# A change to a kernel

A Trainium2 kernel in Tile for eight cores. Each change is traced through the code before it is run; then its result is given, and at the end why.

## The inputs

From the reference program:

~~~python
kernel_name = 'mk_hybrid_d1_jaxref_r8_ab27fc'
~~~

The reference program's inputs, by name, type and shape, before any split over the cores:

~~~text
L0_attn_a_x: bfloat16 [8, 512, 128]
L0_attn_a_W_in: bfloat16 [128, 256]
L0_attn_a_b_in: bfloat16 [256]
L0_attn_a_W_gate: bfloat16 [128, 256]
L0_attn_a_b_gate: bfloat16 [256]
L0_attn_a_conv_w: bfloat16 [256, 1, 4]
L0_attn_a_conv_b: bfloat16 [256]
L0_attn_a_A_log: bfloat16 [256, 16]
L0_attn_a_D_skip: bfloat16 [256]
L0_attn_a_W_delta: bfloat16 [256, 256]
L0_attn_a_b_delta: bfloat16 [256]
L0_attn_a_W_B: bfloat16 [256, 16]
L0_attn_a_W_C: bfloat16 [256, 16]
L0_attn_a_W_out: bfloat16 [256, 128]
L0_attn_a_b_out: bfloat16 [128]
L0_attn_b_w_qkv: bfloat16 [128, 384]
L0_attn_b_b_qkv: bfloat16 [384]
L0_attn_b_w_out: bfloat16 [128, 128]
L0_attn_b_b_out: bfloat16 [128]
L0_ffn_wg: bfloat16 [8, 128]
L0_ffn_bg: bfloat16 [8]
L0_ffn_Wgate: bfloat16 [8, 512, 128]
L0_ffn_Wup: bfloat16 [8, 512, 128]
L0_ffn_Wdown: bfloat16 [8, 128, 512]
~~~

## The kernel

This version passes the check below.

~~~python
from contextlib import ExitStack
import numpy as np
import ml_dtypes
from concourse import mybir
F32, BF, HF = mybir.dt.float32, mybir.dt.bfloat16, mybir.dt.float16
AF = mybir.ActivationFunctionType
OP = mybir.AluOpType
AX = mybir.AxisListType
NEG = -1e30
SCALE = 8 ** -0.5
LIMIT = 60.0
def input_shard_spec():
    every = (("core_a", "core_b", "hbm"), None, None)
    return {k: every for k in ("L0_attn_a_x", "L0_ffn_Wgate", "L0_ffn_Wup", "L0_ffn_Wdown")}
def _consts():
    eye = np.eye(128)
    j = np.arange(128)[:, None]
    i = np.arange(256)[None, :] - 64
    inside = (np.abs(i - j) <= 64) & (j % 32 != 0)
    win = np.where(inside, 0.0, NEG)
    bd = np.kron(np.eye(8), np.ones((16, 1)))
    sel = np.kron(np.ones((4, 1)), np.kron(np.eye(4), np.ones((8, 1))))
    hsel = np.kron(np.eye(16), np.ones((8, 1)))
    onehot = np.zeros((128, 16, 128))
    onehot[np.arange(16), np.arange(16)] = 1
    sthot = np.zeros((128, 2, 128))
    for t in range(2):
        for hh in range(8):
            sthot[8 * t + hh, t, 16 * hh : 16 * hh + 16] = 1
    full = np.zeros((128, 4, 512))
    for b in range(4):
        qi = np.arange(128)[:, None] + 128 * b
        kj = np.arange(512)[None, :]
        full[:, b] = np.where((kj % 32 == 0) | (np.abs(qi - kj) <= 64), 0.0, NEG)
    edge = np.concatenate([inside[:64, :128], inside[64:, 128:]], axis=0)
    near = [eye, bd, sel, hsel, np.where(inside, 1.0, 0.0), np.where(edge, 1.0, 0.0)]
    far = [onehot.reshape(128, 2048), sthot.reshape(128, 256), full.reshape(128, 2048), win, np.where(edge, 0.0, NEG)]
    return [np.concatenate(t, axis=1).astype(ml_dtypes.bfloat16) for t in (near, far)]
def kernel(tc, ins, outs):
    nc = tc.nc
    I = {k[3:]: v for k, v in ins.items()}
    V, S, G, T, SY = nc.vector, nc.scalar, nc.gpsimd, nc.tensor, nc.sync
    EN = mybir.EngineType
    near_np, far_np = _consts()
    near_d = nc.inline_tensor(near_np, name="near")
    far_d = nc.inline_tensor(far_np, name="far")
    with (
        tc.sbuf_pool(name="w", bufs=1) as wp,
        tc.sbuf_pool(name="t", bufs=2) as tp,
        tc.psum_pool(name="ps", bufs=2) as pp,
        tc.psum_pool(name="pw", bufs=3) as pq_,
    ):
        def ps(shape=(128, 512), dt=F32):
            return pp.tile(list(shape), dt, name="ps", tag="ps")
        def pw(shape=(128, 2, 512), dt=F32):
            return pq_.tile(list(shape), dt, name="pw", tag="pw")
        def col(h):
            return slice(256 * h, 256 * h + 256)
        neghalf = wp.tile([128, 2], F32, name="neghalf")
        G.memset(neghalf[:], -0.5)
        xz = [wp.tile([128, 516], HF, name=f"xz{k}") for k in range(2)]
        for z in xz:
            G.memset(z[:, 0:4], 0.0)
        dAs = [wp.tile([128, 2, 512], F32, name=f"dA{k}") for k in range(4)]
        for d in dAs:
            G.memset(d[:, :, 0:1], 0.0)
        zero = wp.tile([128, 512], BF, name="zero")
        V.memset(zero[:], 0.0)
        ones = wp.tile([1, 128], BF, name="ones")
        V.memset(ones[:], 1.0)
        warm = wp.tile([1, 2], F32, name="warm")
        V.memset(warm[:], 0.0)
        x0 = wp.tile([128, 4, 128], BF, name="x0")
        for b, eng in ((0, SY), (2, S)):
            eng.dma_start(out=x0[:, b : b + 2, :], in_=I["attn_a_x"][0, 128 * b : 128 * b + 256, :].rearrange("(p b) d -> p b d", b=2))
        alog = wp.tile([128, 2, 16], BF, name="alog")
        SY.dma_start(out=alog[:], in_=I["attn_a_A_log"][:, :].rearrange("(k p) n -> p k n", p=128))
        near = wp.tile([128, near_np.shape[1]], BF, name="near")
        SY.dma_start(out=near[:], in_=near_d[:, :])
        cuts = ((0, 128), (128, 136), (136, 140), (140, 156), (156, 412), (412, 540))
        identb, bd, sel, hsel, win01, edge01 = (near[:, a:b] for a, b in cuts)
        convw = wp.tile([128, 2, 4], BF, name="convw")
        G.dma_start(out=convw[:], in_=I["attn_a_conv_w"][:, :, :].rearrange("(k p) o t -> p k (o t)", p=128))
        vrow = wp.tile([10, 128], BF, name="vrow")
        w_in = wp.tile([128, 256], BF, name="w_in")
        w_bc = wp.tile([128, 2, 32], BF, name="w_bc")
        def vload(k, nm, eng):
            eng.dma_start(out=vrow[2 * k : 2 * k + 2, :], in_=I["attn_a_" + nm][:].rearrange("(k p) -> k p", p=128))
        vload(0, "b_in", SY)
        SY.dma_start(out=w_in[:], in_=I["attn_a_W_in"][:, :])
        G.dma_start(out=w_bc[:, :, 0:16], in_=I["attn_a_W_B"][:, :].rearrange("(k p) n -> p k n", p=128))
        G.dma_start(out=w_bc[:, :, 16:32], in_=I["attn_a_W_C"][:, :].rearrange("(k p) n -> p k n", p=128))
        vload(2, "b_gate", SY)
        vload(4, "D_skip", SY)
        w_delta = wp.tile([128, 2, 256], BF, name="w_delta")
        SY.dma_start(out=w_delta[:], in_=I["attn_a_W_delta"][:, :].rearrange("(k p) n -> p k n", p=128))
        raw = wp.tile([128, 3, 4, 128], BF, name="raw")
        for m, nm in enumerate(("ffn_Wgate", "ffn_Wup")):
            SY.dma_start(out=raw[:, m, :, :], in_=I[nm][0, :, :].rearrange("(k p) d -> p k d", p=128))
        SY.dma_start(out=raw[:, 2, :, :].rearrange("p k h -> p (k h)"), in_=I["ffn_Wdown"][0, :, :])
        w_gate = wp.tile([128, 256], BF, name="w_gate")
        row = wp.tile([1, 392], BF, name="row")
        vrow2 = wp.tile([10, 128], BF, name="vrow2")
        ba_out, bb_out, bv_row, bg_row = row[:, 0:128], row[:, 128:256], row[:, 256:384], row[:, 384:392]
        w_out = wp.tile([128, 2, 128], BF, name="w_out")
        w_qkv = wp.tile([128, 384], BF, name="w_qkv")
        w_o = wp.tile([128, 128], BF, name="w_o")
        far = wp.tile([128, far_np.shape[1]], BF, name="far")
        onehot = far[0:16, 0:2048].rearrange("p (h k) -> p h k", h=16)
        sthot = far[0:16, 2048:2304].rearrange("p (t k) -> p t k", t=2)
        maskfull = far[:, 2304:4352].rearrange("p (b k) -> p b k", b=4)
        win, edge = far[:, 4352:4608], far[:, 4608:4736]
        def late_loads():
            SY.dma_start(out=w_gate[:], in_=I["attn_a_W_gate"][:, :])
            SY.dma_start(out=row[:, 0:128], in_=I["attn_a_b_out"][:].rearrange("(o d) -> o d", o=1))
            SY.dma_start(out=row[:, 128:256], in_=I["attn_b_b_out"][:].rearrange("(o d) -> o d", o=1))
            SY.dma_start(out=row[:, 256:384], in_=I["attn_b_b_qkv"][256:384].rearrange("(o d) -> o d", o=1))
            SY.dma_start(out=row[:, 384:392], in_=I["ffn_bg"][:].rearrange("(o d) -> o d", o=1))
            SY.dma_start(out=vrow2[0:2, :], in_=I["attn_b_b_qkv"][0:256].rearrange("(k p) -> k p", p=128))
            SY.dma_start(out=vrow2[2:10, :], in_=I["ffn_wg"][:, :])
            SY.dma_start(out=w_out[:], in_=I["attn_a_W_out"][:, :].rearrange("(k p) n -> p k n", p=128))
            SY.dma_start(out=w_qkv[:], in_=I["attn_b_w_qkv"][:, :])
            SY.dma_start(out=w_o[:], in_=I["attn_b_w_out"][:, :])
            SY.dma_start(out=far[:], in_=far_d[:, :])
        def keep_warm(n, width=512):
            p = pw()
            for k in range(n):
                T.matmul(p[:, 0, 0:width], zero[:, 0:128], zero[:, 0:width], start=True, stop=True)
        manual = ExitStack()
        manual.enter_context(tc.manual_schedule(engines={EN.PE, EN.Activation, EN.DVE, EN.Pool}))
        def ln_steps(x, xn, h):
            st = tp.tile([128, 2, 6], F32, name="st")
            mv = tp.tile([128, 2, 2], F32, name="mv")
            rs = tp.tile([128, 2], F32, name="rs")
            for b in range(2):
                V.bn_stats(st[:, b, :], x[:, 2 * h + b, :])
            for b in range(2):
                V.bn_aggr(mv[:, b, :], st[:, b, :])
            V.tensor_scalar(out=rs[:], in0=mv[:, :, 1], scalar1=1e-5, scalar2=None, op0=OP.add)
            G.tensor_tensor(out=rs[:], in0=rs[:], in1=neghalf[:, 0:2], op=OP.pow)
            yield
            for b in range(2):
                V.tensor_scalar(
                    out=xn[:, 2 * h + b, :], in0=x[:, 2 * h + b, :], scalar1=mv[:, b, 0:1], scalar2=rs[:, b : b + 1],
                    op0=OP.subtract, op1=OP.mult,
                )
            yield
        def layernorm(x, xn, h):
            for _ in ln_steps(x, xn, h):
                pass
        def alt(h, b):
            return slice(256 * h + b, 256 * h + 256, 2)
        def turn_steps(xn, o, h):
            pt = ps((128, 2, 128), HF)
            for b in range(2):
                T.transpose(pt[:, b, :], xn[:, 2 * h + b, :], identh[:])
            S.copy(o[:, col(h)].rearrange("p (t b) -> p b t", b=2), pt[:])
            yield
        def transposed(xn, o, h):
            for _ in turn_steps(xn, o, h):
                pass
        def steps(*gens):
            for g in gens:
                yield from g
        def finish(g):
            for _ in g:
                pass
        xn0 = wp.tile([128, 4, 128], HF, name="xn0")
        xT = wp.tile([128, 512], HF, name="xT")
        act = wp.tile([128, 2, 512], HF, name="act")
        sg = wp.tile([128, 2, 512], HF, name="sg")
        delta = wp.tile([128, 2, 512], F32, name="delta")
        u = wp.tile([128, 2, 512], HF, name="u")
        uT = wp.tile([128, 2, 4, 128], HF, name="uT")
        Btok = wp.tile([128, 4, 16], F32, name="Btok")
        identh = wp.tile([128, 128], HF, name="identh")
        negA = wp.tile([128, 2, 16], F32, name="negA")
        convf = wp.tile([128, 2, 4], F32, name="convf")
        dgw = wp.tile([128, 2, 5, 128], BF, name="dgw")
        vec = wp.tile([128, 10], F32, name="vec")
        wts = wp.tile([128, 8, 3, 4, 128], BF, name="wts")
        wgt, wut, wdt = (wts[:, :, m, :, :] for m in range(3))
        mine = wp.tile([128, 3, 4, 128], BF, name="mine")
        b_in, conv_b, b_gate, b_delta, d_skip = (vec[:, 2 * k : 2 * k + 2] for k in range(5))
        keep_warm(9)
        S.activation(warm[:, 1:2], warm[:, 0:1], AF.Exp)
        vload(1, "conv_b", S)
        vload(3, "b_delta", S)
        l0, l1 = ln_steps(x0, xn0, 0), ln_steps(x0, xn0, 1)
        next(l0)
        V.tensor_copy(identh[:], identb)
        next(l1)
        S.activation(negA[:], alog[:], AF.Exp)
        S.activation(warm[:, 1:2], warm[:, 0:1], AF.Silu)
        next(l0)
        V.tensor_copy(convf[:], convw[:])
        def tap(eng, dt, k):
            if eng is S:
                S.mul(dgw[:, dt, k, :], identb, convf[:, dt, k : k + 1])
            else:
                eng.tensor_scalar(out=dgw[:, dt, k, :], in0=identb, scalar1=convf[:, dt, k : k + 1], scalar2=None, op0=OP.mult)
        def in_proj(h):
            c = slice(4 + 256 * h, 260 + 256 * h)
            pzs = [ps((128, 256)) if h else pw((128, 256)) for _ in range(2)]
            for dt in range(2):
                T.matmul(pzs[dt][:], w_in[:, 128 * dt : 128 * dt + 128], xT[:, col(h)], start=True, stop=True)
            V.tensor_scalar(out=xz[0][:, c], in0=pzs[0][:], scalar1=b_in[:, 0:1], scalar2=None, op0=OP.add)
            S.activation(xz[1][:, c], pzs[1][:], AF.Identity, bias=b_in[:, 1:2])
        for k in (2, 3):
            tap(G, 1, k)
        next(l1)
        transposed(xn0, xT, 0)
        tap(S, 1, 0)
        p = ps((128, 10), BF)
        T.transpose(p[:], vrow[:], identb[:10, :10])
        V.tensor_copy(vec[:], p[:])
        keep_warm(1, 256)
        for k in range(4):
            tap(V, 0, k)
        in_proj(0)
        transposed(xn0, xT, 1)
        tap(S, 1, 1)
        keep_warm(1, 256)
        def conv(h):
            pc = pw((128, 2, 256))
            for dt in range(2):
                for k in range(4):
                    T.matmul(pc[:, dt, :], dgw[:, dt, k, :], xz[dt][:, 1 + k + 256 * h : 257 + k + 256 * h], start=k == 0, stop=k == 3)
            for dt in range(2):
                S.activation(act[:, dt, col(h)], pc[:, dt, :], AF.Silu, bias=conv_b[:, dt : dt + 1])
        def turn_weights(m):
            pt = ps((128, 4, 128), BF)
            for k in range(4):
                T.transpose(pt[:, k, :], raw[:, m, k, :], identb)
            V.tensor_copy(mine[:, m, :, :], pt[:])
        def in_tokens(h):
            pb = ps((128, 2, 16))
            for b in range(2):
                for k in range(2):
                    T.matmul(pb[:, b, :], act[:, k, 256 * h + 128 * b : 256 * h + 128 * b + 128], w_bc[:, k, 0:16], start=k == 0, stop=k == 1)
            V.tensor_copy(Btok[:, 2 * h : 2 * h + 2, :], pb[:])
        conv(0)
        in_proj(1)
        conv(1)
        V.tensor_scalar(out=negA[:], in0=negA[:], scalar1=-1.0, scalar2=None, op0=OP.mult)
        for dt in range(2):
            V.tensor_scalar(out=dgw[:, dt, 4, :], in0=identb, scalar1=d_skip[:, dt : dt + 1], scalar2=None, op0=OP.mult)
        pd = pw()
        def step_sizes(h):
            for dt in range(2):
                for k in range(2):
                    T.matmul(pd[:, dt, col(h)], w_delta[:, k, 128 * dt : 128 * dt + 128], act[:, k, col(h)], start=k == 0, stop=k == 1)
        step_sizes(0)
        in_tokens(0)
        turn_weights(0)
        turn_weights(1)
        step_sizes(1)
        in_tokens(1)
        pcr = ps((16, 512))
        for k in range(2):
            T.matmul(pcr[:], w_bc[:, k, 16:32], act[:, k, :], start=k == 0, stop=k == 1)
        crow = wp.tile([16, 512], HF, name="crow")
        V.tensor_copy(crow[:], pcr[:])
        cdram = nc.dram_tensor("cdram", (16, 512), HF)
        SY.dma_start(out=cdram[:, :], in_=crow[:])
        cb = wp.tile([128, 16, 512], HF, name="cb")
        for a, b in ((0, 1), (1, 4), (4, 10), (10, 16)):
            SY.dma_start(out=cb[:, a:b, :], in_=cdram[a:b, :].unsqueeze(0).to_broadcast([128, b - a, 512]))
        late_loads()
        dgBs, pBs, hcs = {}, {}, {}
        def prep(n, eng, split=0):
            dgBs[n] = tp.tile([128, 4, 128], HF, name="dgB", bufs=3)
            for b in range(4):
                if eng is S and b >= split:
                    S.mul(dgBs[n][:, b, :], identh[:], Btok[:, b, n : n + 1])
                else:
                    (V if eng is S else eng).tensor_scalar(out=dgBs[n][:, b, :], in0=identh[:], scalar1=Btok[:, b, n : n + 1], scalar2=None, op0=OP.mult)
        for dt in range(2):
            S.activation(delta[:, dt, :], pd[:, dt, :], AF.Softplus, bias=b_delta[:, dt : dt + 1])
        prep(0, G)
        for dt in range(2):
            V.tensor_tensor(out=u[:, dt, :], in0=delta[:, dt, :], in1=act[:, dt, :], op=OP.mult)
        for dt in range(2):
            pu = ps((128, 4, 128), HF)
            for b in range(4):
                T.transpose(pu[:, b, :], u[:, dt, 128 * b : 128 * b + 128], identh[:])
            V.tensor_copy(uT[:, dt, :, :], pu[:])
        prep(1, V)
        turn_weights(2)
        def inputs(n):
            for dt in range(2):
                S.activation(dAs[n % 4][:, dt, 1:512], delta[:, dt, 1:512], AF.Exp, scale=negA[:, dt, n : n + 1])
            if n == 0:
                pBs[n] = [ps(), ps()]
            else:
                p = pw()
                pBs[n] = [p[:, 0, :], p[:, 1, :], p[:].rearrange("p a t -> p (a t)")]
            for dt in range(2):
                for b in range(4):
                    T.matmul(pBs[n][dt][:, 128 * b : 128 * b + 128], uT[:, dt, b, :], dgBs[n][:, b, :], start=True, stop=True)
        def gather(n):
            for dt in range(2):
                T.matmul(yacc[:, dt, :], identh[:], hcs[n][:, dt, :], start=False, stop=n == 15)
        inputs(0)
        yacc = pw()
        for dt in range(2):
            T.matmul(yacc[:, dt, :], dgw[:, dt, 4, :], act[:, dt, :], start=True, stop=False)
        x1 = wp.tile([128, 4, 128], F32, name="x1")
        vec2 = wp.tile([128, 2], F32, name="vec2")
        wgT = wp.tile([128, 8], BF, name="wgT")
        bq, bk = vec2[:, 0:1], vec2[:, 1:2]
        for n in range(16):
            if n + 1 < 16:
                inputs(n + 1)
            else:
                pg = pw()
                for dt in range(2):
                    T.matmul(pg[:, dt, :], w_gate[:, 128 * dt : 128 * dt + 128], xT[:], start=True, stop=True)
                S.activation(warm[:, 1:2], warm[:, 0:1], AF.Silu)
                for dt in range(2):
                    S.activation(sg[:, dt, :], pg[:, dt, :], AF.Silu, bias=b_gate[:, dt : dt + 1])
            if n + 2 < 16:
                prep(n + 2, S, n % 2)
            h = tp.tile([128, 2, 512], HF, name="h", bufs=3)
            if n == 0:
                for dt in range(2):
                    V.tensor_tensor_scan(h[:, dt, :], dAs[0][:, dt, :], pBs[0][dt][:], 0.0, OP.mult, OP.add)
            else:
                V.tensor_tensor_scan(
                    h[:].rearrange("p a t -> p (a t)"), dAs[n % 4][:].rearrange("p a t -> p (a t)"), pBs[n][2], 0.0, OP.mult, OP.add
                )
            hcs[n] = tp.tile([128, 2, 512], HF, name="hc", bufs=3)
            for dt in range(2):
                (G if n < 15 else V).tensor_tensor(out=hcs[n][:, dt, :], in0=h[:, dt, :], in1=cb[:, n, :], op=OP.mult)
            if n > 0:
                gather(n - 1)
            if n == 1:
                with tc.collective(replica_groups=[list(range(8))], shared_outs=[wts[:]], sems=1) as cc:
                    cc.remote_dma_broadcast_einops(
                        wts[:].rearrange("p e m k d -> p e (m k d)"), mine[:].rearrange("p m k d -> p (m k d)"),
                        remote_sem=cc.sems[0], repeat="R p f -> S p R f",
                    )
                    cc.wait_inc(cc.sems[0], 16, acquire=[wts[:]])
            if 11 < n < 15:
                keep_warm(1)
            if n == 6:
                p = ps((128, 10), BF)
                T.transpose(p[:], vrow2[:], identb[:10, :10])
                S.copy(vec2[:], p[:, 0:2])
                S.copy(wgT[:], p[:, 2:10])
        gather(15)
        def bias_rows(po, brow):
            T.matmul(po[:].rearrange("p b d -> p (b d)"), ones[:], brow, start=True, stop=False, skip_group_check=True)
        def scan_out(h):
            c = col(h)
            gated = tp.tile([128, 2, 256], HF, name="gated")
            V.tensor_tensor(out=gated[:], in0=yacc[:, :, c], in1=sg[:, :, c], op=OP.mult)
            yield
            po = ps((128, 2, 128))
            bias_rows(po, ba_out.unsqueeze(1).to_broadcast([1, 2, 128]))
            for b in range(2):
                for k in range(2):
                    T.matmul(po[:, b, :], gated[:, k, alt(0, b)], w_out[:, k, :], start=False, stop=k == 1, skip_group_check=True)
            V.tensor_tensor(out=x1[:, 2 * h : 2 * h + 2, :], in0=po[:], in1=x0[:, 2 * h : 2 * h + 2, :], op=OP.add)
        def ffn_pre(x, h, xTb, wr, xn, split=False):
            yield from ln_steps(x, xn, h)
            yield from turn_steps(xn, xTb, h)
            pl = ps((128, 2, 8))
            for b in range(2):
                T.matmul(pl[:, b, :], xTb[:, alt(h, b)], wgT[:], start=b == 0, stop=False, skip_group_check=True)
                T.matmul(pl[:, b, :], ones[:], bg_row, start=False, stop=True, skip_group_check=True)
            if split:
                yield
            m8 = tp.tile([128, 2, 8], F32, name="m8")
            for b in range(2):
                V.max(m8[:, b, :], pl[:, b, :])
            dm = tp.tile([128, 2, 1], F32, name="dm")
            V.tensor_tensor(out=dm[:], in0=m8[:, :, 0:1], in1=m8[:, :, 1:2], op=OP.subtract)
            th = tp.tile([128, 2, 1], F32, name="th")
            ga = tp.tile([128, 2, 8], F32, name="ga")
            gb = tp.tile([128, 2, 8], F32, name="gb")
            for b in range(2):
                V.tensor_scalar(out=ga[:, b, :], in0=pl[:, b, :], scalar1=m8[:, b, 1:2], scalar2=0.5, op0=OP.is_ge, op1=OP.mult)
                if b == 0:
                    S.activation(th[:], dm[:], AF.Tanh, scale=0.5)
                V.scalar_tensor_tensor(out=gb[:, b, :], in0=pl[:, b, :], scalar=m8[:, b, 0:1], in1=ga[:, b, :], op0=OP.is_ge, op1=OP.subtract)
            yield
            for b in range(2):
                V.scalar_tensor_tensor(
                    out=wr[:, 2 * h + b, :], in0=gb[:, b, :], scalar=th[:, b, :], in1=ga[:, b, :], op0=OP.mult, op1=OP.add
                )
            yield
            pt = ps((8, 2, 128), HF)
            for b in range(2):
                T.transpose(pt[:, b, :], wr[:, 2 * h + b, :], identh[:])
            wT = tp.tile([8, 256], HF, name="wT")
            S.copy(wT[:].rearrange("e (t b) -> e b t", b=2), pt[:])
            SY.dma_start(out=wdram[h][:, :], in_=wT[:])
            for a, b in ((3, 5), (5, 8)):
                SY.dma_start(out=wbs[h][:, a:b, :], in_=wdram[h][a:b, :].unsqueeze(0).to_broadcast([128, b - a, 256]))
            yield
        wdram = [nc.dram_tensor(f"wdram{k}", (8, 256), HF) for k in range(2)]
        wbs = [wp.tile([128, 8, 256], HF, name=f"wb{k}") for k in range(2)]
        def ffn(x, xo, xTb, wr, first, side0, done0, side1, late=iter(()), twice=False):
            pas, xes, pgs, sls, hhs = {}, {}, {}, {}, {}
            def weigh(n):
                h, e = divmod(n, 8)
                xes[n] = tp.tile([128, 256], HF, name="xe", bufs=6)
                if e < 3:
                    pwe = ps((128, 256))
                    for b in range(2):
                        T.matmul(pwe[:, alt(0, b)], wr[:, 2 * h + b, e : e + 1].to_broadcast([128, 128]), identh[:], start=True, stop=True)
                    V.tensor_tensor(out=xes[n][:], in0=pwe[:], in1=xTb[:, col(h)], op=OP.mult)
                else:
                    G.tensor_tensor(out=xes[n][:], in0=wbs[h][:, e, :], in1=xTb[:, col(h)], op=OP.mult)
            def gate(n, now=True):
                h, e = divmod(n, 8)
                pg = pw((128, 4, 256))
                for k in range(4):
                    T.matmul(pg[:, k, :], wgt[:, e, k, :], xTb[:, col(h)], start=True, stop=True)
                pgs[n] = pg
                if now:
                    silu(n)
            def silu(n):
                sls[n] = tp.tile([128, 4, 256], HF, name="sl", bufs=4)
                S.activation(sls[n][:], pgs[n][:], AF.Silu)
            def up(n):
                h, e = divmod(n, 8)
                pu = pw((128, 4, 256))
                for k in range(4):
                    T.matmul(pu[:, k, :], wut[:, e, k, :], xes[n][:], start=True, stop=True)
                hhs[n] = tp.tile([128, 4, 256], HF, name="hh", bufs=3)
                for k in (slice(0, 2), slice(2, 4)) if n == 15 else (slice(0, 4),):
                    V.tensor_tensor(out=hhs[n][:, k, :], in0=pu[:, k, :], in1=sls[n][:, k, :], op=OP.mult)
            def down(n):
                h, e = divmod(n, 8)
                if e == 0:
                    pas[h] = ps((128, 2, 128))
                    bias_rows(pas[h], zero[0:1, 0:256])
                for k in range(4):
                    for b in range(2):
                        T.matmul(
                            pas[h][:, b, :], hhs[n][:, k, alt(0, b)], wdt[:, e, k, :],
                            start=False, stop=(e == 7 and k == 3), skip_group_check=True,
                        )
                if e == 7:
                    V.tensor_tensor(out=xo[:, 2 * h : 2 * h + 2, :], in0=pas[h][:], in1=x[:, 2 * h : 2 * h + 2, :], op=OP.add)
            gate(0, False)
            if twice:
                next(first)
            next(first, None)
            silu(0)
            gate(1)
            next(first, None)
            weigh(0)
            weigh(1)
            finish(first)
            gate(2)
            for n in range(16):
                if twice and n < 5:
                    next(side0, None)
                up(n)
                if n + 3 < 16:
                    gate(n + 3)
                if n == 5:
                    finish(side0)
                if n < 9:
                    weigh(n + 2)
                if 6 < n < 12:
                    weigh(n + 4)
                if n > 0:
                    down(n - 1)
                if n == 8:
                    done0()
                if n < 5:
                    next(side0, None)
                elif n > 7:
                    next(side1, None)
            finish(late)
            down(15)
            finish(side1)
        kst = wp.tile([128, 16, 16], HF, name="kst")
        vaug = wp.tile([128, 4, 16, 9], BF, name="vaug")
        vst = wp.tile([128, 2, 8, 9], BF, name="vst")
        bdf = wp.tile([128, 8], F32, name="bdf")
        self_ = wp.tile([128, 4], F32, name="self_")
        onesf16 = wp.tile([16, 1], F32, name="onesf16")
        xnb = wp.tile([128, 4, 128], HF, name="xnb")
        aT = wp.tile([128, 512], HF, name="aT")
        q = wp.tile([128, 512], HF, name="q")
        kb = wp.tile([128, 512], HF, name="kb")
        kr = wp.tile([128, 4, 512], HF, name="kr")
        sq = wp.tile([128, 2, 512], BF, name="sq")
        def attn_consts():
            G.memset(kst[:], 0.0)
            G.memset(vaug[:, :, :, 8:9], 1.0)
            for t in range(2):
                G.tensor_copy(vst[:, t, :, 8:9], bd.unsqueeze(2))
            G.tensor_copy(bdf[:], bd)
            G.tensor_copy(self_[:], sel)
            G.memset(onesf16[:], 1.0)
        def attn_pre(h):
            c = col(h)
            yield from ln_steps(x2, xnb, h)
            yield from turn_steps(xnb, aT, h)
            pk = ps((128, 256))
            pq = pw((128, 256)) if h else ps((128, 256))
            for m, p in ((1, pk), (0, pq)):
                T.matmul(p[:], w_qkv[:, 128 * m : 128 * m + 128], aT[:, c], start=True, stop=True)
            S.activation(kb[:, c], pk[:], AF.Identity, bias=bk)
            V.tensor_scalar(out=q[:, c], in0=pq[:], scalar1=bq, scalar2=SCALE, op0=OP.add, op1=OP.mult)
            for r in range(4):
                (V if h else G).tensor_scalar(out=kr[:, r, c], in0=kb[:, c], scalar1=self_[:, r : r + 1], scalar2=None, op0=OP.mult)
                if r == 1 and h == 0:
                    yield
            yield
            js = (1,) if h == 0 else (0, 2, 3)
            pv = ps((128, len(js), 128))
            bias_rows(pv, bv_row.unsqueeze(1).to_broadcast([1, len(js), 128]))
            for k, j in enumerate(js):
                for o, a, m in ((0, 128 * j - 64, 128),) if j else ((0, 448, 64), (64, 0, 64)):
                    T.matmul(pv[o : o + m, k, :], aT[:, a : a + m], w_qkv[:, 256:384], start=False, stop=True, skip_group_check=True)
            for k, j in enumerate(js):
                V.tensor_copy(vaug[:, j, :, 0:8], pv[:, k, :].rearrange("p (h i) -> p h i", i=8))
            for g in range(4):
                G.tensor_copy(kst[32 * g : 32 * g + 32, 4 * g : 4 * g + 4, 8 * h : 8 * h + 8], kr[32 * g : 32 * g + 32, :, 256 * h : 256 * h + 256 : 32])
            G.tensor_tensor(out=sq[:, 0, c], in0=q[:, c], in1=q[:, c], op=OP.mult)
            G.tensor_tensor(out=sq[:, 1, c], in0=kb[:, c], in1=kb[:, c], op=OP.mult)
            yield
        def strided_values():
            pvs = ps((128, 128))
            T.matmul(pvs[:], ones[:], bv_row, start=True, stop=False)
            aTst = wp.tile([128, 8, 16], HF, name="aTst")
            G.tensor_copy(aTst[:], aT[:, 0:512:32].unsqueeze(1).to_broadcast([128, 8, 16]))
            T.matmul(pvs[:], aTst[:].rearrange("p a b -> p (a b)"), w_qkv[:, 256:384], start=False, stop=True)
            for t in range(2):
                V.tensor_tensor(
                    out=vst[:, t, :, 0:8],
                    in0=pvs[:, 64 * t : 64 * t + 64].rearrange("p (h i) -> p h i", i=8),
                    in1=bdf[:].unsqueeze(2).to_broadcast([128, 8, 8]),
                    op=OP.mult,
                )
        flag = wp.tile([1, 1], mybir.dt.int32, name="flag")
        def largest():
            mx2 = wp.tile([16, 2], F32, name="mx2")
            for m in range(2):
                pn = ps((16, 512))
                T.matmul(pn[:], hsel, sq[:, m, :], start=True, stop=True)
                V.reduce_max(mx2[:, m : m + 1], pn[:], axis=AX.X)
            big = wp.tile([16, 1], F32, name="big")
            V.tensor_tensor(out=big[:], in0=mx2[:, 0:1], in1=mx2[:, 1:2], op=OP.mult)
            V.tensor_scalar(out=big[:], in0=big[:], scalar1=LIMIT * LIMIT, scalar2=None, op0=OP.is_le)
            yield
            pf = ps((1, 1))
            T.matmul(pf[:], big[:], onesf16[:], start=True, stop=True)
            V.tensor_copy(flag[:], pf[:])
            yield
        on = wp.tile([128, 4, 16, 8], HF, name="on")
        oT = wp.tile([128, 512], HF, name="oT")
        pst = wp.tile([128, 2, 512], BF, name="pst")
        pch = wp.tile([128, 3, 16, 256], BF, name="pch")
        ped = wp.tile([128, 16, 128], BF, name="ped")
        x2 = wp.tile([128, 4, 128], F32, name="x2")
        x3 = wp.tile([128, 4, 128], F32, name="x3")
        xTbs = [wp.tile([128, 512], HF, name=f"xTb{k}") for k in range(2)]
        wrs = [wp.tile([128, 4, 8], HF, name=f"wr{k}") for k in range(2)]
        xns = [wp.tile([128, 4, 128], HF, name=f"xn{k}") for k in range(2)]
        def strided_scores(shift):
            pss = pw()
            for t in range(2):
                T.matmul(pss[:, t, :], kst[:, 8 * t : 8 * t + 8, :].rearrange("p h k -> p (h k)"), q[:], start=True, stop=shift is None, skip_group_check=True)
                if shift is not None:
                    T.matmul(pss[:, t, :], sthot[:, t, :], shift[:], start=False, stop=True, skip_group_check=True)
            S.activation(pst[:], pss[:], AF.Exp)
        def spot(h):
            g, r = divmod(h, 4)
            return 8 * (g // 2) + 4 * (r // 2) + 2 * (g % 2) + r % 2
        def scores(j, w, shift, masked=True):
            pe = pw((128, 2, 2, 256))
            if masked:
                for gi in range(2):
                    T.matmul(
                        pe[:, gi, :, :], identb, win.unsqueeze(1).to_broadcast([128, 2, 256]),
                        start=True, stop=False, skip_group_check=True,
                    )
            a, b = 128 * j - 64, 128 * j - 128
            for ri in range(2):
                r = 2 * (w % 2) + ri
                for gi in range(2):
                    g = 2 * (w // 2) + gi
                    rows = slice(32 * g, 32 * g + 32)
                    T.matmul(
                        pe[:, gi, ri, :], kr[rows, r, a : a + 128], q[rows, b : b + 256],
                        start=not masked, stop=shift is None, skip_group_check=True,
                    )
                    if shift is not None:
                        T.matmul(pe[:, gi, ri, :], onehot[:, 4 * g + r, :], shift[:, b : b + 256], start=False, stop=True, skip_group_check=True)
            S.activation(pch[:, j - 1, 4 * w : 4 * w + 4, :], pe[:].rearrange("p a b t -> p (a b) t"), AF.Exp)
        def mask(j, w):
            p = pch[:, j - 1, 4 * w : 4 * w + 4, :]
            V.tensor_tensor(out=p, in0=p, in1=win01.unsqueeze(1).to_broadcast([128, 4, 256]), op=OP.mult)
        def edge_scores(gg, shift, masked=True):
            pe = pw((128, 8, 128))
            for hf in range(2) if masked else ():
                T.matmul(
                    pe[:, 4 * hf : 4 * hf + 4, :], identb, edge.unsqueeze(1).to_broadcast([128, 4, 128]),
                    start=True, stop=False, skip_group_check=True,
                )
            for k in (0, 4, 1, 5, 2, 6, 3, 7):
                g, r = divmod(8 * gg + k, 4)
                rows = slice(32 * g, 32 * g + 32)
                for o, a, b in ((0, 448, 384), (64, 0, 0)):
                    T.matmul(
                        pe[o : o + 64, k, :], kr[rows, r, a : a + 64], q[rows, b : b + 128],
                        start=not masked, stop=shift is None, skip_group_check=True,
                    )
                    if shift is not None:
                        T.matmul(pe[o : o + 64, k, :], onehot[:, 8 * gg + k, 0:64], shift[:, b : b + 128], start=False, stop=True, skip_group_check=True)
            S.activation(ped[:, 8 * gg : 8 * gg + 8, :], pe[:], AF.Exp)
        def edge_mask(gg):
            p = ped[:, 8 * gg : 8 * gg + 8, :]
            G.tensor_tensor(out=p, in0=p, in1=edge01.unsqueeze(1).to_broadcast([128, 8, 128]), op=OP.mult)
        def values(b):
            pO = ps((128, 16, 9))
            for t in range(2):
                T.matmul(
                    pO[:, 8 * t : 8 * t + 8, :].rearrange("p h i -> p (h i)"), pst[:, t, 128 * b : 128 * b + 128],
                    vst[:, t, :, :].rearrange("p h i -> p (h i)"), start=t == 0, stop=False, skip_group_check=True,
                )
            sides = ((b, 128, slice(64, 128)), (b + 1, 0, slice(0, 64)))
            for j, lo, part in sorted(sides, key=lambda t: t[0] in (0, 4)):
                for h in range(16):
                    if j in (0, 4):
                        pt, v = ped[part, h, :], vaug[part, 0, h, :]
                    else:
                        pt, v = pch[:, j - 1, spot(h), lo : lo + 128], vaug[:, j, h, :]
                    T.matmul(pO[:, h, :], pt, v, start=False, stop=True, skip_group_check=True)
            return pO
        def normalised(b, pO):
            rc = tp.tile([128, 16, 1], F32, name="rc")
            V.reciprocal(rc[:], pO[:, :, 8:9])
            V.tensor_tensor(out=on[:, b, :, :], in0=pO[:, :, 0:8], in1=rc[:].to_broadcast([128, 16, 8]), op=OP.mult)
        def attn_post(h):
            pt = ps((128, 2, 128), HF)
            for b in range(2):
                T.transpose(pt[:, b, :], on[:, 2 * h + b, :, :].rearrange("p h i -> p (h i)"), identh[:])
            V.tensor_copy(oT[:, col(h)], pt[:].rearrange("p b t -> p (b t)"))
            yield
            po = ps((128, 2, 128))
            bias_rows(po, bb_out.unsqueeze(1).to_broadcast([1, 2, 128]))
            for b in range(2):
                T.matmul(po[:, b, :], oT[:, alt(h, b)], w_o[:], start=False, stop=True, skip_group_check=True)
            V.tensor_tensor(out=x3[:, 2 * h : 2 * h + 2, :], in0=po[:], in1=x2[:, 2 * h : 2 * h + 2, :], op=OP.add)
            yield from ffn_pre(x3, h, xTbs[1], wrs[1], xns[1], split=h == 0)
        def first_scores():
            for w in range(2):
                scores(1, w, None, False)
                yield
        def attend():
            pre1 = attn_pre(1)
            next(pre1)
            scores(1, 2, None, False)
            mask(1, 0)
            keep_warm(4)
            next(pre1)
            scores(1, 3, None, False)
            keep_warm(2)
            next(pre1)
            mask(1, 1)
            keep_warm(1)
            next(pre1)
            mask(1, 2)
            edge_scores(0, None)
            edge_scores(1, None)
            finish(pre1)
            scores(2, 0, None)
            mask(1, 3)
            big = largest()
            next(big)
            scores(2, 1, None)
            strided_scores(None)
            scores(2, 2, None)
            strided_values()
            scores(2, 3, None)
            next(big)
            normalised(0, values(0))
            normalised(1, values(1))
            scores(3, 0, None)
            post = attn_post(0)
            next(post)
            scores(3, 1, None)
            next(post)
            scores(3, 2, None)
            scores(3, 3, None)
            keep_warm(2)
            next(post)
            next(post)
            keep_warm(1)
            return post
        def later():
            for b in (2, 3):
                pO = values(b)
                yield
                normalised(b, pO)
                yield
            yield from attn_post(1)
        def attend_shifted():
            shift = true_max()
            strided_scores(shift)
            for gg in range(2):
                edge_scores(gg, shift)
            for j in range(1, 4):
                for w in range(4):
                    scores(j, w, shift)
            for b in range(2):
                normalised(b, values(b))
            post = attn_post(0)
            for _ in range(4):
                next(post)
            return post
        def true_max():
            mx = wp.tile([128, 4, 16], F32, name="mx")
            for b in range(4):
                for g in range(4):
                    for r in range(4):
                        pm = ps()
                        T.matmul(pm[:], identb, maskfull[:, b, :], start=True, stop=False, skip_group_check=True)
                        T.matmul(
                            pm[:], q[32 * g : 32 * g + 32, 128 * b : 128 * b + 128], kr[32 * g : 32 * g + 32, r, :],
                            start=False, stop=True, skip_group_check=True,
                        )
                        V.reduce_max(mx[:, b, 4 * g + r : 4 * g + r + 1], pm[:], axis=AX.X)
            nm = wp.tile([128, 4, 16], BF, name="nm")
            V.tensor_scalar(out=nm[:], in0=mx[:], scalar1=-1.0, scalar2=None, op0=OP.mult)
            pt = ps((16, 4, 128), BF)
            for b in range(4):
                T.transpose(pt[:, b, :], nm[:, b, :], identb)
            shift = wp.tile([16, 512], BF, name="shift")
            V.tensor_copy(shift[:], pt[:].rearrange("p b t -> p (b t)"))
            return shift
        c0, c1 = (steps(scan_out(h), ffn_pre(x1, h, xTbs[0], wrs[0], xns[0], split=h == 0)) for h in range(2))
        next(c0)
        next(c1)
        keep_warm(2)
        next(c0)
        attn_consts()
        keep_warm(10)
        next(c0)
        next(c0)
        next(c0)
        ffn(x1, x2, xTbs[0], wrs[0], c0, c1, lambda: None, attn_pre(0), first_scores())
        post = attend()
        safe_heads = nc.values_load(flag[0:1, 0:1], min_val=0, max_val=16)
        every = wp.tile([128, 2, 8, 256], BF, name="every")
        x4 = wp.tile([128, 4, 128], BF, name="x4")
        with tc.collective(replica_groups=[list(range(8))], shared_outs=[every[:]], sems=2) as cc:
            def send(h):
                cc.remote_dma_broadcast_einops(
                    every[:, h, :, :], x4[:, 2 * h : 2 * h + 2, :].rearrange("p b d -> p (b d)"), remote_sem=cc.sems[h], repeat="R p f -> S p R f"
                )
            def second(post):
                S.activation(warm[:, 1:2], warm[:, 0:1], AF.Silu)
                ffn(x3, x4, xTbs[1], wrs[1], post, later(), lambda: send(0), iter(()), twice=True)
                send(1)
            with tc.If(safe_heads > 15, preferred_fallthrough_block=True) as safe:
                second(post)
            with safe.Else():
                second(attend_shifted())
            for h in range(2):
                cc.wait_inc(cc.sems[h], 16, acquire=[every[:, h, :, :]])
                SY.dma_start(
                    out=outs[0][:, 256 * h : 256 * h + 256, :].rearrange("r (p b) d -> p r (b d)", b=2), in_=every[:, h, :, :]
                )
        manual.close()
~~~

## The check

Each version is built for the chip and then run in the instruction-level simulator with its race detector on. The run must end, and the outputs must be finite and agree with the reference within bounds. A version can fail by a data race, a semaphore race, a deadlock, NaN or inf, wrong values, a read of memory that it has not written, or a refusal by the build. The simulator fills memory that was never written with NaN and refuses most reads of bytes that still belong to an earlier tile. Tile gives a tile its slot at its first write; tiles of one tag take their slots in the order in which the code first writes them, while other ready work may be reordered; a deadlock over slots is found when the kernel is built. The race detector takes semaphore waits and drains, with what follows from them, as order. Queue order serves between TensorE's matmuls and transposes, except in the row-tile case below; on another engine it does not order a compute instruction's write after an earlier compute instruction's read, whatever the distance. It also counts as data races, when nothing orders them, two engines on one PSUM bank and 32-partition quadrant, reads included; two matmuls from different row tiles of one tiling mode into one bank and quadrant; and two Pool instructions in which different Q7 cores both read or both write the same 16 partitions, the cores being counted from each operand's start partition. A wait on an engine's compute instruction covers its earlier compute instructions. Most reads of SBUF or PSUM bytes last written under another tensor's name are refused, padding included.

## Change 1, to the kernel above

~~~diff
--- before.py
+++ after.py
@@ -401,7 +401,7 @@
             yield
         wdram = [nc.dram_tensor(f"wdram{k}", (8, 256), HF) for k in range(2)]
         wbs = [wp.tile([128, 8, 256], HF, name=f"wb{k}") for k in range(2)]
-        def ffn(x, xo, xTb, wr, first, side0, done0, side1, late=iter(()), twice=False):
+        def ffn(x, xo, xTb, wr, first, side0, done0, side1, late=iter(()), fill=iter(())):
             pas, xes, pgs, sls, hhs = {}, {}, {}, {}, {}
             def weigh(n):
                 h, e = divmod(n, 8)
@@ -446,20 +446,20 @@
                 if e == 7:
                     V.tensor_tensor(out=xo[:, 2 * h : 2 * h + 2, :], in0=pas[h][:], in1=x[:, 2 * h : 2 * h + 2, :], op=OP.add)
             gate(0, False)
-            if twice:
-                next(first)
             next(first, None)
             silu(0)
             gate(1)
+            next(fill, None)
             next(first, None)
             weigh(0)
             weigh(1)
             finish(first)
             gate(2)
+            next(fill, None)
             for n in range(16):
-                if twice and n < 5:
-                    next(side0, None)
                 up(n)
+                if n == 0:
+                    finish(fill)
                 if n + 3 < 16:
                     gate(n + 3)
                 if n == 5:
@@ -621,7 +621,7 @@
             p = ped[:, 8 * gg : 8 * gg + 8, :]
             G.tensor_tensor(out=p, in0=p, in1=edge01.unsqueeze(1).to_broadcast([128, 8, 128]), op=OP.mult)
         def values(b):
-            pO = ps((128, 16, 9))
+            pO = (pw if b == 2 else ps)((128, 16, 9))
             for t in range(2):
                 T.matmul(
                     pO[:, 8 * t : 8 * t + 8, :].rearrange("p h i -> p (h i)"), pst[:, t, 128 * b : 128 * b + 128],
@@ -695,15 +695,14 @@
             keep_warm(2)
             next(post)
             next(post)
-            keep_warm(1)
+            next(post)
             return post
         def later():
-            for b in (2, 3):
-                pO = values(b)
-                yield
-                normalised(b, pO)
-                yield
-            yield from attn_post(1)
+            pO = values(2)
+            yield
+            normalised(2, pO)
+            yield
+            normalised(3, values(3))
         def attend_shifted():
             shift = true_max()
             strided_scores(shift)
@@ -715,7 +714,7 @@
             for b in range(2):
                 normalised(b, values(b))
             post = attn_post(0)
-            for _ in range(4):
+            for _ in range(5):
                 next(post)
             return post
         def true_max():
@@ -760,7 +759,7 @@
                 )
             def second(post):
                 S.activation(warm[:, 1:2], warm[:, 0:1], AF.Silu)
-                ffn(x3, x4, xTbs[1], wrs[1], post, later(), lambda: send(0), iter(()), twice=True)
+                ffn(x3, x4, xTbs[1], wrs[1], post, attn_post(1), lambda: send(0), iter(()), fill=later())
                 send(1)
             with tc.If(safe_heads > 15, preferred_fallthrough_block=True) as safe:
                 second(post)
~~~

### Trace

1. The hunks, in the diff's order.
 - `ffn` signature: `twice` becomes `fill`, default `iter(())`.
 - `ffn` head and loop: the extra `next(first)` and the second `next(side0, None)` per trip go. `next(fill, None)` is added after `gate(1)` and after `gate(2)`, and `finish(fill)` after `up(0)`.
 - `values(b)`: `pO` for b = 2 moves from tag `ps` (2 slots of one bank) to `pw` (3 slots of two banks).
 - `attend`: the last `keep_warm(1)` becomes a fifth `next(post)`.
 - `later`: `values(2)`, yield, `normalised(2)`, yield, `normalised(3, values(3))`. `attn_post(1)` is no longer in it.
 - `attend_shifted`: `range(4)` becomes `range(5)`.
 - `second`: `side0` is `attn_post(1)`, and `fill` is `later()`.

2. Yields of `attn_post(h)`: (1) after `oT`; (2) after `x3` and the statistics; (3) after the normalising; (4) after `turn_steps`. For h = 0, `split` adds (5) after the `pl` matmuls. Then come (6) after `gb`, (7) after `wr` and (8) after the `wbs` DMAs. Five `next(post)` in `attend` must be counted: `next(post)` after `scores(3, 0)`, after `scores(3, 1)`, then two after `keep_warm(2)`, then the new one. That is five, so the generator stops at (5) with `pl` written. The shifted path also makes five calls and stops at the same place.

3. Does the head of `ffn` consume `first` in step? After `gate(0, False)`, one `next(first, None)` runs (5) to (6): `V.max`, `dm`, `ga`, `gb`. Formerly (4)→(5)→(6) ran there, so the removed call is exactly the one moved out. The next call reaches (7), which writes `wrs[1][:, 0:2, :]`, before `weigh(0)` reads `wr[:, 0, 0:1]`. `finish(first)` issues `wT` and the `wbs[0]` DMAs before `weigh(3)` at n = 1. Closed.

4. Does the first `ffn` change? It passed no `twice`, so its removed lines never ran. Its `fill` is an empty iterator, and both `next(fill, None)` and `finish(fill)` accept that. The default object is shared between calls, but an exhausted iterator stays harmless.

5. Sources of `values(2)` and `values(3)`. For b = 2 the sides are j = 2 and 3, read from `pch[:, 1]` and `pch[:, 2]`, all written by `scores(2, 0..3)` and `scores(3, 0..3)` in `attend`. For b = 3, j = 3 reads `pch[:, 2]` and j = 4 reads `ped[0:64]`, written by `edge_scores(0)` and `(1)`. The shifted path rewrites all of these first. `vaug[:, 0]`, `[:, 2]` and `[:, 3]` come from `attn_pre(1)`. Closed.

6. Are `on` and `oT` written before use? `normalised(2)` fills `on[:, 2]` before the loop. `finish(fill)` in trip 0 fills `on[:, 3]`. The first `next(side0, None)` is at the end of trip 0 and transposes `on[:, 2]` and `on[:, 3]`. Order holds.

7. Is `side0` fast enough with one step per trip? End of n = 0: (1). n = 1: (2). n = 2: (3). n = 3: (4), which writes `xTb[:, 256:512]`. n = 4: `pl` and (6), as `split` is false for h = 1. In n = 5 the order is `up(5)`, `gate(8)`, `finish(side0)`. `gate(8)` is the first reader of `xTb[:, col(1)]`, after n = 3. `weigh(8)` at n = 6 reads `wr[:, 2]`, written by `finish(side0)` in n = 5. `weigh(11)` at n = 7 reads `wbs[1]`, loaded by that same finish. Closed.

8. `pw` slots. `gate(0)` holds one until `silu(0)`. `gate(1)` is released by its own `silu`. `values(2)` holds one across `gate(2)`, released by `normalised(2)`. At most `pO`, `gate(1)` and `gate(2)` overlap: three of three, and each release is earlier in program order than the next need. `up(0)` and `gate(3)` follow after `normalised(2)`. No cycle.

9. `ps` slots within `second`. `pl` is read by (6) and is then done. `weigh(0)`, `weigh(1)`, the `wr` transpose, `values(3)`, `weigh(2)` and the `oT` transpose each finish before the next-but-one. At n = 1, `down(0)` takes `pas[0]` and keeps it to n = 8. Beside it come `po` (n = 1), `pt` (n = 3), `pl` (n = 4), `pt` (n = 5), then the `pwe` of experts 8, 9 and 10, one at a time. `pas[0]` ends in `down(7)` at n = 8, and `pas[1]` begins at n = 9. Two slots suffice if `pl` from before the `If` frees its slot at its last read.

10. That condition is the new point: `pl` of `attend` is written before `tc.If` and read inside the safe branch only. Formerly no rotating tile crossed the `If`. Would the slot stay taken until after both branches? Then `pas[0]` and `po` at n = 1 would want the one remaining slot and the build would find a deadlock. The printed lines do not show where the release is put. A release follows all accessors, and the last accessor is the `scalar_tensor_tensor` for `gb` inside the branch. In the `Else` branch no instruction reads that `pl`. This stays as an uncertainty rather than a finding.

11. Do the data cross soundly? `V.max` in the branch waits for matmuls issued before the `If`. `xTbs[1]` and `x3` already cross it in the same way, so such waits exist. Between `pl`'s write and its read, `gate(0)` writes other banks, since two live tiles never share a bank.

12. Is `pO` legal in `pw`? 16 × 9 fp32 is 576 bytes, inside one bank of the slot. `start=t == 0` clears the bank's bits on all four quadrants, and the t = 1 columns are overwritten on clear bits, as the Trainium skill's PSUM page states. The value matmuls then add. All K are 128 rows for b = 2, so no row tiles differ. VectorE reads it after TensorE, under Tile's waits, and no other engine touches those banks.

13. `tp` rings: `rc` has two slots, used in turn and finished at once. `sl` with four holds n, n + 1, n + 2 and n + 3. `m8`, `ga`, `gb` and `th` are allocated after the split, inside the branch. `xe` use is unchanged. Dropping `keep_warm(1)` removes only a write that nothing read.

14. `send(0)` stays at n = 8, after `down(7)` writes `x4[:, 0:2]`. `send(1)` follows `down(15)`. The semaphores are untouched.

15. Weighing: values, readers and slots all close on the printed order. The riskiest new access is the read of `pl` across the `If`, closed for order by the `next(first, None)` that reads it before any later `ps` tile in the branch. The remaining doubt is the slot's release there, which would be a deadlock at build. The forecast is a pass.

Verdict before the run: it passes the check (chance of passing: 68 in 100).

### Result

The version deadlocked.

~~~text
concourse.bass_interp.DeadlockException: Deadlock detected!
Tile ps_1857 (needed by I-1858, InstMatmult from kernel.py::353) is waiting for a slot of tag 'ps' (without tag= or offset=, a tile's tag is its name) of pool 'ps' (bufs=2); all of that tag's slots are held by ps_1653, ps_1847.
If the tiles on a line above must be live at the same time, raise bufs= for their tag or give some of them another tag.
Core 0, ins I-1859, InstMatmult from kernel.py::652 deadlocked waiting for instruction I-1858, InstMatmult from kernel.py::353 to start in instruction I-1859
Core 0, ins I-1860, InstMatmult from kernel.py::652 deadlocked waiting for instruction I-1858, InstMatmult from kernel.py::353 to start in instruction I-1860
Core 0, ins I-1860, InstMatmult from kernel.py::652 deadlocked waiting for instruction I-1859, InstMatmult from kernel.py::652 to start in instruction I-1860
Core 0, ins I-1861, InstTensorTensor from kernel.py::653 deadlocked waiting for instruction I-1859, InstMatmult from kernel.py::652 to complete in instruction I-1861
Core 0, ins I-1861, InstTensorTensor from kernel.py::653 deadlocked waiting for instruction I-1858, InstMatmult from kernel.py::353 to complete in instruction I-1861
Core 0, ins I-1861, InstTensorTensor from kernel.py::653 deadlocked waiting for instruction I-1860, InstMatmult from kernel.py::652 to complete in instruction I-1861
Core 0, ins I-1865, InstBNStats from kernel.py::136 deadlocked waiting for instruction I-1861, InstTensorTensor from kernel.py::653 to complete in instruction I-1865
Core 0, ins I-1866, InstBNStats from kernel.py::136 deadlocked waiting for instruction I-1861, InstTensorTensor from kernel.py::653 to complete in instruction I-1866
Core 0, ins I-1866, InstBNStats from kernel.py::136 deadlocked waiting for instruction I-1865, InstBNStats from kernel.py::136 to start in instruction I-1866
Core 0, ins I-1867, InstBNStatsAggregate from kernel.py::138 deadlocked waiting for inst
~~~

## Trying a fix

Step 10 found this fault. `ps_1857` is `po` at n = 1 (matmuls at 353 and 652); beside `pas[0]` in `ps_1847`, `ps_1653` is likely the `pl` written before `tc.If`. A repair can write and read `pl` within one arm, in both arms.

~~~diff
--- before.py
+++ after.py
@@ -696,5 +696,4 @@
             next(post)
             next(post)
-            next(post)
             return post
         def later():
@@ -715,5 +714,5 @@
                 normalised(b, values(b))
             post = attn_post(0)
-            for _ in range(5):
+            for _ in range(4):
                 next(post)
             return post
@@ -759,4 +758,5 @@
                 )
             def second(post):
+                next(post)
                 S.activation(warm[:, 1:2], warm[:, 0:1], AF.Silu)
                 ffn(x3, x4, xTbs[1], wrs[1], post, attn_post(1), lambda: send(0), iter(()), fill=later())
~~~

Both paths now enter `second` after yield (4). Its `next(post)` writes `pl`, and the first `next` in `ffn` makes the last read, so no `ps` tile crosses the `If`. At n = 1 only `pas[0]` is then held beside `po`. The later `pt`, `pl` and `pwe` tiles come one at a time. A second fault could lie in the `pw` ring with `pO`, but its counts close at three, so a pass is likely. Chance of passing: 87 in 100.

The patched version passed the check.

The run confirms that the `ps` deadlock is gone and that the `pw` ring with `pO` builds. The three edits were tested only together, and the patched version was not run on a chip. The patch cures the fault for the check. It gives up issuing the `pl` matmuls before the If, and `keep_warm(1)` stays out. The extra step could also go after `gate(0, False)` in `ffn`, for the second call alone, where `if twice:` had it; that placement was not run with this change.

## Why change 1 failed

The deciding rule is that a slot taken before the If and last read in an arm is not given back within that arm. It is read from the message and from the patched version, which passed; the printed code does not state it. Before the change, `attend` stopped at four steps and `if twice: next(first)` took the fifth inside the arm, so no rotating PSUM tile crossed the If.

On a chip. The build stops while the instructions are being ordered, so no program exists and nothing reaches a chip.

The trace in hindsight. Step 10 found the place and named the resulting deadlock, then left it as "an uncertainty rather than a finding". Its reason was that "the last accessor is the `scalar_tensor_tensor` for `gb` inside the branch". That assumed a release inside the arm for a tile first written outside it.

Step 9 rested on the same condition: "Two slots suffice if `pl` ... frees its slot at its last read". Step 15 said that "values, readers and slots all close", but what it closed for `pl` was order of access, which is not release of a slot.

The printed code gave warning: step 10 itself noted that "formerly no rotating tile crossed the `If`". Counting `pl`, `pas[0]` and `po` against `bufs=2` gives three at n = 1.

Step 11's comparison with `xTbs[1]` and `x3` holds for the data but proves nothing about slots, since both lie in a `bufs=1` pool under their own names. Step 9 also speaks of "experts 8, 9 and 10"; they are n = 8, 9 and 10, which are experts 0, 1 and 2 of the second half. Step 7 calls `gate(8)` the first reader of `xTb[:, col(1)]`; the `pl` matmuls at n = 4 read it earlier, though still after its write at n = 3, so nothing turns on it.

To carry over. When a change moves a tile's first write or last read across `tc.If`, list every rotating tile written before it and read inside an arm. Count its slot as taken for the whole `If`, both arms included, together with each arm's long-lived tiles of that tag.
